# A change to a kernel

A Trainium2 kernel in raw Bass. Each change is traced through the code before it is run; then its result is given, and at the end why.

## The inputs

From the reference program:

~~~python
kernel_name = 'mk_early_fusion_embed_d1_tok_img512_r4_3cd7f2'
~~~

The reference program's inputs, by name, type and shape:

~~~text
x: float32 [8, 3, 224, 224]
x_txt: int32 [8, 512]
L0_tok_w: float32 [128, 768]
L0_tok_b: float32 [128]
L0_txt_w: float32 [50257, 128]
L0_attn_Wqkv: float32 [128, 384]
L0_attn_Wpos: float32 [128, 128]
L0_attn_u_bias: float32 [8, 16]
L0_attn_v_bias: float32 [8, 16]
L0_attn_Wproj: float32 [128, 128]
L0_attn_bproj: float32 [128]
L0_ffn_fc1_w: float32 [512, 128]
L0_ffn_fc1_b: float32 [512]
L0_ffn_fc2_w: float32 [64, 512]
L0_ffn_fc2_b: float32 [64]
~~~

## The kernel

This version passes the check below. Parts that the changes do not touch are left out, as marked.

~~~python
from contextlib import ExitStack
import concourse.bass as bass
from concourse import mybir
F32 = mybir.dt.float32
BF16 = mybir.dt.bfloat16
I32 = mybir.dt.int32
ALU = mybir.AluOpType
ACT = mybir.ActivationFunctionType
AXIS_X = mybir.AxisListType.X
BATCH = 8
CH = 128
HEADS = 8
DH = CH // HEADS
IMG = 196
TXT = 512
SEQ = IMG + TXT
TILES = 6
TP = SEQ // TILES
HALF = SEQ // 2
KP = 6
HID = 512
LOW = CH // 2
EPS = 1e-5
SCALE = DH**-0.5
GROUP = 4
ROWS = 120
STEPS = 6
SLOTS = 6
Q_PARTS = (0, 0, 0, 1, 1, 2)
K_PARTS = (0, 1, 2, 0, 1, 0)
PACKED = SLOTS * DH
EXTRA = 3
VW = 32
UNITS = HEADS // GROUP
def rows_of(t):
    return min(ROWS, SEQ - t * ROWS)
class Tally:
    def __init__(self, sem, per, before=0):
        self.sem, self.per, self.before, self.n = sem, per, before, 0
    def start(self, it):
        self.base, self.n = it * self.per + self.before, 0
    def inc(self, instruction):
        instruction.then_inc(self.sem, 1)
        self.n += 1
        return self.base + self.n
    def close(self):
        assert self.n == self.per, (self.n, self.per)
def alone(eng):
    eng.nop(nofuse=True)
def tiles3(ap, width):
    return ap[:, :, 0:3 * width].rearrange("p a (b c) -> p a b c", b=3)
def spread(ap, n):
    return ap.unsqueeze(2).broadcast_to([ap.shape[0], ap.shape[1], n])
def spread_to(ap, shape, axis):
    return ap.unsqueeze(axis).broadcast_to(shape)
SIDE = {"emb": 1, "emb_turn": 2, "norm_turn": 2, "proj": 4, "v": 2, "heads": 3, "back": 2, "out": 2,
        "low": 1, "fc1": 4, "fc2": 1}
HALF_TILES = TILES // 2
CHUNKS = HID // 128
LOWS = TILES // 2
SPLITS = (0, 1)
SPLIT_Q, SPLIT_K = SPLITS
SLOTS_U = STEPS * GROUP
SLOTS_B = UNITS * SLOTS_U
HALF_Q = STEPS // 2 * ROWS
STEPS_B = UNITS * STEPS
THIRD = 2 * GROUP
THIRDS_U = SLOTS_U // THIRD
THIRDS_B = UNITS * THIRDS_U
LEAD = 20
LAG = 2
PV_FROM = 2
COLS = 2 * ROWS
PAIR = 2
RAW_RING = 4
PAIRS_B = SLOTS_B // PAIR
SHIFT_RING = 3
EARLY_EMB, EARLY_TURN, EARLY_SQUARE = 4, 6, 14
FIN_STEPS = 8
PRESETS = RAW_RING + 2 * UNITS
AT_PROJ = (4, 5, 27, 29)
AT_HEADS = (9, 10, 11)
AT_BACK = (13, 14)
AT_OUT = (16, 17)
AT_LOW = 26
AT_FC1 = (28, 30, 32, 33)
AT_EMB = (34, 35)
AT_EMB_TURN = (36, 37)
AT_FC2 = (38, 39, 40, 41, 42, 43)
AT_V = (44, 45)
AT_NORM_TURN = (46, 47)
AT_FIRST = (6, 29)
AT_REST = (7, 30)
AT_SECOND = (8, 31)
AT_LAST = (9, 32)
AT_FIN_MEAN, AT_FIN_SQUARE, AT_FIN_VAR, AT_FIN_LOW = 18, 20, 22, 25
AT_GELU = 34
AT_MEAN, AT_SQUARE, AT_VAR = 38, 40, 42
def count(b, per, n):
    value = b * per + n
    return None if isinstance(value, int) and value <= 0 else value
def exists(b, n=0, per=1):
    return not isinstance(b, int) or 0 <= b * per + n < BATCH * per
def layer(nc, io, out):
    dram = {name: nc.dram_tensor("scratch_" + name, shape, dt, kind="Internal").ap() for name, shape, dt in (
        ("raw", (UNITS, GROUP, SEQ * (SEQ + 1)), F32),
    )}
    with ExitStack() as ctx:
        def sb(name, shape, dt=F32):
            return ctx.enter_context(nc.sbuf_tensor("s_" + name, shape, dt))
        def psum(name, shape, dt=F32):
            return ctx.enter_context(nc.psum_tensor(name, shape, dt))
        def sem(name):
            return ctx.enter_context(nc.semaphore(name))
# ... lines 115 to 175 left out
        ps_key = psum("ps_key", [128, 2, 512])
# ... lines 177 to 181 left out
        def three(width, bank=None):
            bank = ps_side[:] if bank is None else bank
            return bank[:, 0:3 * width].rearrange("p (b c) -> p b c", b=3)
# ... lines 185 to 194 left out
        pos_scored = sem("pos_scored")
        pos_read = sem("pos_read")
        key_scored = sem("key_scored")
        summed = sem("summed")
# ... lines 199 to 221 left out
        def reached(job, b, i=0):
            return count(b, SIDE[job], i + 1)
        block = ctx.enter_context(nc.Block())
        @block.sync
        def _(sp):
            def load_pack(dst, src, parts_of, g, at, arrived):
                for s, part in enumerate(parts_of):
                    sp.dma_start(dst[s * DH:(s + 1) * DH, :, at], src[g * GROUP * DH:(g + 1) * GROUP * DH, part, at]
                                 ).then_inc(arrived, 16)
            def load_q(b, g, half):
                used_by = SLOTS_U * (g - UNITS) + SLOTS_U // 2 * (half + 1)
                if (used := count(b, SLOTS_B, used_by)) is not None:
                    sp.wait_ge(key_scored, used)
                    alone(sp)
                sp.wait_ge(third_part, count(b, 2, 2))
                alone(sp)
                at = slice(0, HALF_Q) if half == 0 else slice(HALF_Q, SEQ)
                load_pack(q_pack[g], parts[SPLIT_Q], Q_PARTS, g, at, q_in[g][half])
            def load_k(b, g):
                if (used := count(b, SLOTS_B, SLOTS_U * (g - 1))) is not None:
                    sp.wait_ge(key_scored, used)
                    alone(sp)
                sp.wait_ge(third_part, count(b, 2, 3))
                alone(sp)
                load_pack(k_pack[g], parts[SPLIT_K], K_PARTS, g, slice(0, SEQ), k_in[g])
            def load_shifted(b, k):
                g, t = k // STEPS % UNITS, k % STEPS
                if (used := count(b, SLOTS_B, GROUP * (k - SHIFT_RING + 1))) is not None:
                    sp.wait_ge(turned, used)
                alone(sp)
                last = 2 * (k + (1 if t < STEPS - 1 else 0)) + 1
                for w in range(last - RAW_RING + 1, last + 1):
                    sp.wait_ge(raw_stored[w % RAW_RING], count(b, 16 * PAIRS_B // RAW_RING, 16 * (w // RAW_RING + 1)))
                    alone(sp)
                rows = dram["raw"][g, :, SEQ:SEQ * (SEQ + 1)].rearrange("h (n m) -> n h m", m=SEQ)
                sp.dma_start(shifted[k % SHIFT_RING][0:rows_of(t)], rows[t * ROWS:t * ROWS + rows_of(t)]
                             ).then_inc(shifted_in[k % SHIFT_RING], 16)
# ... lines 259 to 281 left out
            def batch(b):
                for k in range(STEPS_B):
                    if exists(b, (k + SHIFT_RING - 1) // STEPS, UNITS):
                        load_shifted(b, k + SHIFT_RING - 1)
                    if k == 0 and not (isinstance(b, int) and b == 0):
                        load_q(b, 1, 1)
                    if k == 1:
                        load_k(b, 1)
                    if k == 3 and exists(b + 1):
                        load_q(b + 1, 0, 0)
                    if k == 6 and exists(b + 1):
                        load_q(b + 1, 0, 1)
                    if k == 9 and exists(b + 1):
                        load_q(b + 1, 1, 0)
                        load_k(b + 1, 0)
# ... lines 297 to 302 left out
        def _(pool):
# ... lines 304 to 322 left out
            def keep_h(b):
                pool.wait_ge(emptied["emb_turn"], reached("emb_turn", b, 1))
                if (used := count(b, 1, 0)) is not None:
                    pool.wait_ge(h_moved, used)
                alone(pool)
                pool.tensor_copy(h_next[:], h[:]).then_inc(h_kept, 1)
            def move_h(b):
                pool.wait_ge(h_kept, count(b, 1, 1))
                if (used := count(b, 1, 0)) is not None:
                    pool.wait_ge(biased, used)
                alone(pool)
                pool.tensor_copy(h_now[:], h_next[:]).then_inc(h_moved, 1)
            def inverse_root(b, src, ready, dst, done):
                pool.wait_ge(ready, count(b, 1, 1))
                pool.tensor_tensor(dst[:], src[:], minus_half[:], ALU.pow).then_inc(done, 1)
            def spread_v(b, g):
                pool.wait_ge(emptied["v"], reached("v", b, 1))
                if (used := count(b, THIRDS_B, THIRDS_U * (g - 1))) is not None:
                    pool.wait_ge(weighed, used)
                alone(pool)
                pool.tensor_copy(v_ones[g][:, :, :, 0:DH],
                                 v_rows[:, :, g * GROUP * DH:(g + 1) * GROUP * DH]
                                 .rearrange("p j (h d) -> p j h d", h=GROUP)).then_inc(v_spread, 1)
            def add_bias(b):
                pool.wait_ge(h_moved, count(b, 1, 1))
                pool.tensor_tensor(fin_h[:], h_now[:], spread_to(b_proj[:], [TP, TILES, CH], 1),
                                   ALU.add).then_inc(biased, 1)
            def store_result(b):
                pool.wait_ge(result_ok, count(b, 1, 1))
                alone(pool)
                pool.dma_start(out[b].rearrange("(p j) c -> p j c", j=TILES), fin_h[:]
                               ).then_inc(result_stored, 16)
                pool.wait_ge(result_stored, count(b, 16, 16))
            def center(b):
                pool.wait_ge(mean_step, count(b, 2, 2))
                if (used := count(b, 1, -2)) is not None:
                    pool.wait_ge(low_ok, used)
                    pool.wait_ge(both_ok, used)
                pool.tensor_tensor(normed, h[:], spread(mean[:], CH), ALU.subtract).then_inc(centered_ok, 1)
            def normalize(b):
                inverse_root(b, var, var_ok, rstd, rstd_ok)
                pool.wait_ge(rstd_ok, count(b, 1, 1))
                pool.tensor_tensor(normed, normed, spread(rstd[:], CH), ALU.mult).then_inc(normed_ok, 1)
            def fin_center(b):
                pool.wait_ge(fin_step, count(b, FIN_STEPS, 5))
                pool.tensor_tensor(heads, fin_h[:], spread(fin_mean[:], CH), ALU.subtract
                                   ).then_inc(fin_centered, 1)
            def fin_normalize(b):
                inverse_root(b, fin_var, fin_var_ok, fin_rstd, fin_rstd_ok)
                pool.wait_ge(fin_rstd_ok, count(b, 1, 1))
                pool.tensor_tensor(normed, heads, spread(fin_rstd[:], CH), ALU.mult).then_inc(fin_normed, 1)
                pool.wait_ge(fin_normed, count(b, 1, 1))
                pool.tensor_tensor(fin_h[:], fin_h[:], normed, ALU.add).then_inc(both_ok, 1)
# ... lines 376 to 387 left out
            center(1)
            normalize(1)
            pool.wait_ge(finish_consts_in, 16 * 7)
            def batch(b):
                before, next_, after = exists(b - 1), exists(b + 1), exists(b + 2)
                if before:
                    add_bias(b - 1)
                move_h(b)
                if next_:
                    keep_h(b + 1)
                if after:
                    gather(b + 2)
                spread_v(b, 1)
                if before:
                    fin_center(b - 1)
                    fin_normalize(b - 1)
                if after:
                    center(b + 2)
                    normalize(b + 2)
                if before:
                    store_result(b - 1)
                if next_:
                    spread_v(b + 1, 0)
            batch(0)
            with pool.Fori(1, BATCH - 2) as b:
                batch(b)
            batch(BATCH - 2)
            batch(BATCH - 1)
            add_bias(BATCH - 1)
            fin_center(BATCH - 1)
            fin_normalize(BATCH - 1)
            store_result(BATCH - 1)
        @block.tensor
        def _(pe):
            side = {"emptied": None}
            def fill(job, b, i=0, bank=None):
                if bank is not None:
                    return bank
                if side["emptied"] is not None:
                    pe.wait_ge(*side["emptied"])
                side["emptied"] = (emptied[job], reached(job, b, i))
                return ps_side[:]
            def embed(b, half):
                if half == 0:
                    fill("emb", b)
                    pe.wait_ge(patches_in, count(b, 16, 16))
                for c in range(half * KP // 2, (half + 1) * KP // 2):
                    last = pe.matmul(ps_side[:, 0:IMG], tok_w[:, c, :], patches[:, c, :],
                                     start=(c == 0), stop=(c == KP - 1))
                if half == 1:
                    last.then_inc(filled["emb"], 1)
            def turn_embedding(b, a):
                fill("emb_turn", b, a)
                pe.wait_ge(emptied["emb"], reached("emb", b))
                alone(pe)
                for i in range(3):
                    j = 3 * a + i
                    n = (IMG - j + TILES - 1) // TILES
                    last = pe.transpose(three(CH)[0:n, i, :], emb_t[:, j:IMG:TILES], ident[:])
                last.then_inc(filled["emb_turn"], 1)
            def turn_normed(b, a):
                fill("norm_turn", b, a)
                pe.wait_ge(normed_ok, count(b, 1, 1))
                for i in range(3):
                    last = pe.transpose(three(TP)[:, i, :], normed[:, 3 * a + i, :], ident[0:TP, 0:TP])
                last.then_inc(filled["norm_turn"], 1)
            def project(b, i):
                fill("proj", b, i)
                pe.wait_ge(emptied["norm_turn"], reached("norm_turn", b, 1))
                m, a = i // 2, i % 2
                pe.matmul(ps_side[:, 0:HALF], w_qkv[:, m * CH:(m + 1) * CH],
                          normed_t[:, a * HALF:(a + 1) * HALF], start=True, stop=True).then_inc(filled["proj"], 1)
            def project_v(b, a):
                fill("v", b, a)
                pe.wait_ge(emptied["norm_turn"], reached("norm_turn", b, 1))
                for i in range(3):
                    last = pe.matmul(three(CH)[0:TP, i, :], normed_t[:, 3 * a + i:SEQ:TILES],
                                     w_qkv[:, 2 * CH:3 * CH], start=True, stop=True)
                last.then_inc(filled["v"], 1)
            def turn_heads(b, c, bank=None):
                bank = fill("heads", b, c, bank)
                pe.wait_ge(out_read, count(b, THIRDS_B, THIRDS_B))
                for i in range(2):
                    for g in range(UNITS):
                        at = (i * UNITS + g) * 128
                        last = pe.transpose(bank[0:TP, at:at + 128], out_t[g][:, 2 * c + i:SEQ:TILES], ident[:])
                last.then_inc(filled["heads"], 1)
            def turn_back(b, a, bank=None):
                bank = fill("back", b, a, bank)
                pe.wait_ge(emptied["heads"], reached("heads", b, 2))
                for i in range(3):
                    last = pe.transpose(three(TP, bank)[:, i, :], heads[:, 3 * a + i, :], ident[0:TP, 0:TP])
                last.then_inc(filled["back"], 1)
            def project_out(b, a, bank=None):
                bank = fill("out", b, a, bank)
                pe.wait_ge(emptied["back"], reached("back", b, 1))
                for i in range(3):
                    last = pe.matmul(three(CH, bank)[0:TP, i, :], heads_n[:, 3 * a + i, :], w_proj[:],
                                     start=True, stop=True)
                last.then_inc(filled["out"], 1)
            def turn_low(b, bank=None):
                bank = fill("low", b, 0, bank)
                pe.wait_ge(low_ok, count(b, 1, 1))
                alone(pe)
                for s in range(LOWS):
                    last = pe.transpose(bank[0:LOW, s * TP:(s + 1) * TP], low[:, s, :], ident[0:TP, 0:TP])
                last.then_inc(filled["low"], 1)
            def widen(b, c, bank=None):
                bank = fill("fc1", b, c, bank)
                pe.wait_ge(emptied["low"], reached("low", b))
                pe.matmul(bank[:, 0:LOWS * TP], w_up[:, c * 128:(c + 1) * 128], low_t[:],
                          start=True, stop=True).then_inc(filled["fc1"], 1)
            def narrow(b, i):
                s, half = i // 2, i % 2
                if i == 0:
                    fill("fc2", b)
                    pe.wait_ge(activated, count(b, 1, 1))
                for c in range(half * CHUNKS // 2, (half + 1) * CHUNKS // 2):
                    last = pe.matmul(ps_side[0:TP, s * LOW:(s + 1) * LOW], hidden[:, c, s * TP:(s + 1) * TP],
                                     fc2_t[:, c, :], start=(c == 0), stop=(c == CHUNKS - 1))
                if i == 2 * LOWS - 1:
                    last.then_inc(filled["fc2"], 1)
            def score_positions(b, n, bank=ps_pos, before=0):
                g, t, hh = n // SLOTS_U % UNITS, n // GROUP % STEPS, n % GROUP
                if t in (0, STEPS // 2) and hh == 0:
                    pe.wait_ge(q_in[g][t // (STEPS // 2)], count(b, 16 * SLOTS, 16 * SLOTS * (n // SLOTS_B + 1)))
                if (used := count(b, SLOTS_B, n - before)) is not None:
                    pe.wait_ge(pos_read, used)
                rows = rows_of(t)
                for a in range(2):
                    last = pe.matmul(bank[0:rows, a, 0:HALF], q_pack[g][:, hh, t * ROWS:t * ROWS + rows],
                                     pos_pack[:, g * GROUP + hh, a * HALF:(a + 1) * HALF], start=True, stop=True)
                last.then_inc(pos_scored, 1)
            def score_keys(b, n):
                g, t, hh = n // SLOTS_U, n // GROUP % STEPS, n % GROUP
                if t == 0 and hh == 0:
                    pe.wait_ge(k_in[g], count(b, 16 * SLOTS, 16 * SLOTS))
                if (used := count(b, SLOTS_B, n)) is not None:
                    pe.wait_ge(summed, used)
                rows = rows_of(t)
                for a in range(2):
                    last = pe.matmul(ps_key[0:rows, a, 0:HALF], q_pack[g][0:PACKED, hh, t * ROWS:t * ROWS + rows],
                                     k_pack[g][:, hh, a * HALF:(a + 1) * HALF], start=True, stop=True)
                last.then_inc(key_scored, 1)
            def turn(b, n):
                t, hh = n // GROUP % STEPS, n % GROUP
                rows = rows_of(t)
                pe.wait_ge(lowered, count(b, SLOTS_B, n + 1))
                if (used := count(b, SLOTS_B, n)) is not None:
                    pe.wait_ge(expd, used)
                for j in range(TILES):
                    last = pe.transpose(tiles3(ps_turn, ROWS)[0:TP, j // 3, j % 3, 0:rows],
                                        shifted[n // GROUP % SHIFT_RING][0:rows, hh, j:SEQ:TILES],
                                        ident[0:rows, 0:rows])
                last.then_inc(turned, 1)
            def weigh(b, m, j):
                u = m // THIRDS_U
                cols_ = rows_of(m * 2 % STEPS) + rows_of(m * 2 % STEPS + 1)
                if j == 0:
                    pe.wait_ge(expd, count(b, SLOTS_B, THIRD * (m + 1)))
                    if (used := count(b, THIRDS_B, m)) is not None:
                        pe.wait_ge(out_read, used)
                    pe.wait_ge(v_spread, count(b, UNITS, u + 1))
                for hh in range(GROUP):
                    last = pe.matmul(ps_out[hh * VW:(hh + 1) * VW, 0:cols_], v_ones[u % UNITS][:, j, hh, :],
                                     probs_t[m % 2][0:TP, hh, j, 0:cols_], start=(j == 0), stop=(j == TILES - 1))
                if j == TILES - 1:
                    last.then_inc(weighed, 1)
            def tail(b, n):
                if exists(b, n - LAG, SLOTS_B):
                    turn(b, n - LAG)
                j = n % THIRD - PV_FROM
                if 0 <= j < TILES and exists(b, n - THIRD, SLOTS_B):
                    weigh(b, n // THIRD - 1, j)
            def side_jobs(b, n):
                before, next_, after = exists(b - 1), exists(b + 1), exists(b + 2)
                if next_ and n in AT_PROJ:
                    project(b + 1, AT_PROJ.index(n))
                if before and n in AT_HEADS:
                    turn_heads(b - 1, AT_HEADS.index(n))
                if before and n in AT_BACK:
                    turn_back(b - 1, AT_BACK.index(n))
                if before and n in AT_OUT:
                    project_out(b - 1, AT_OUT.index(n))
                if after and n in AT_EMB:
                    embed(b + 2, AT_EMB.index(n))
                if after and n in AT_EMB_TURN:
                    turn_embedding(b + 2, AT_EMB_TURN.index(n))
                if before and n == AT_LOW:
                    turn_low(b - 1)
                if before and n in AT_FC1:
                    widen(b - 1, AT_FC1.index(n))
                if before and n in AT_FC2:
                    narrow(b - 1, AT_FC2.index(n))
                if next_ and n in AT_V:
                    project_v(b + 1, AT_V.index(n))
                if after and n in AT_NORM_TURN:
                    turn_normed(b + 2, AT_NORM_TURN.index(n))
            def batch(b):
                for n in range(SLOTS_B):
                    if exists(b, n + LEAD, SLOTS_B):
                        score_positions(b, n + LEAD)
                    score_keys(b, n)
                    tail(b, n)
                    side_jobs(b, n)
            pe.wait_ge(consts_in, 16 * 3)
            for half in range(2):
                embed(0, half)
            pe.wait_ge(more_consts_in, 16 * 5)
            for a in range(2):
                last = pe.matmul(ps_pos[:, a, 0:HALF], w_pos, pe_t[:, a * HALF:(a + 1) * HALF],
                                 start=True, stop=True)
            last.then_inc(pos_projected, 1)
            for a in range(2):
                turn_embedding(0, a)
            pe.wait_ge(no_bias, 1)
            pe.wait_ge(first_part, 1)
            for a in range(2):
                last = pe.matmul(ps_turn[0:HEADS, a, 0:HALF], v_less_u, rest[:, a * HALF:(a + 1) * HALF],
                                 start=True, stop=True)
            last.then_inc(bias_made, 1)
            pe.wait_ge(finish_consts_in, 16 * 7)
            pe.matmul(ps_key[0:LOW, 0, :], interp_t, fc1_t, start=True, stop=True).then_inc(up_done, 1)
            for a in range(2):
                turn_normed(0, a)
            for i in range(4):
                project(0, i)
            for a in range(2):
                project_v(0, a)
            pe.wait_ge(pos_in, 16 * (UNITS * SLOTS + EXTRA))
            pe.wait_ge(presets, PRESETS)
            pe.wait_ge(up_ok, 1)
            for n in range(LEAD):
                score_positions(0, n, (ps_pos, ps_key)[n % 2], before=1)
                if n in (EARLY_EMB, EARLY_EMB + 1):
                    embed(1, n - EARLY_EMB)
                if n in (EARLY_TURN, EARLY_TURN + 1):
                    turn_embedding(1, n - EARLY_TURN)
                if n >= LEAD - 2:
                    turn_normed(1, n - LEAD + 2)
            batch(0)
            with pe.Fori(1, BATCH - 2) as b:
                side["emptied"] = (emptied["norm_turn"], reached("norm_turn", b + 1, 1))
                batch(b)
            side["emptied"] = (emptied["norm_turn"], reached("norm_turn", BATCH - 1, 1))
            batch(BATCH - 2)
            batch(BATCH - 1)
            last_b = BATCH - 1
            for n in range(SLOTS_B, SLOTS_B + THIRD):
                tail(last_b, n)
            pe.wait_ge(summed, BATCH * SLOTS_B)
            for c in range(3):
                turn_heads(last_b, c, free[c])
            for a in range(2):
                turn_back(last_b, a, free[(3, 0)[a]])
            for a in range(2):
                project_out(last_b, a, free[1 + a])
            turn_low(last_b, free[3])
            for c in range(CHUNKS):
                widen(last_b, c, free[c])
            for c in range(CHUNKS):
                pe.wait_ge(activated, last_b + c + 1)
                for s in range(LOWS):
                    last = pe.matmul(free_fc2[s][0:TP, 0:LOW], hidden[:, c, s * TP:(s + 1) * TP],
                                     fc2_t[:, c, :], start=(c == 0), stop=(c == CHUNKS - 1))
            last.then_inc(filled["fc2"], 1)
        @block.scalar
        def _(act):
            def bias_embedding(b):
                act.wait_ge(filled["emb"], reached("emb", b))
                if (used := reached("emb_turn", b - 1, 1)) is not None:
                    act.wait_ge(filled["emb_turn"], used)
                act.activation(emb_t[:], ps_side[:, 0:IMG], ACT.Identity,
                               bias=cols[:, 0:1]).then_inc(emptied["emb"], 1)
            def square(b):
                act.wait_ge(centered_ok, count(b, 1, 1))
                act.activation(squares, normed, ACT.Square).then_inc(squared, 1)
            def take_normed(b, a):
                act.wait_ge(filled["norm_turn"], reached("norm_turn", b, a))
                if (used := count(b, 4, 0)) is not None:
                    act.wait_ge(filled["proj"], used)
                if (used := count(b, 2, 0)) is not None:
                    act.wait_ge(filled["v"], used)
                act.activation(normed_t[:].rearrange("c (p a b) -> c a b p", a=2, b=3)[:, a], three(TP),
                               ACT.Copy).then_inc(emptied["norm_turn"], 1)
            def take_projection(b, i):
                act.wait_ge(filled["proj"], reached("proj", b, i))
                if i == 0:
                    act.wait_ge(filled["norm_turn"], reached("norm_turn", b, 1))
                if i == 2:
                    if (used := count(b, 1, -1)) is not None:
                        act.wait_ge(fin_normed, used)
                m, a = i // 2, i % 2
                act.activation((q_x, k_x)[m][:, a * HALF:(a + 1) * HALF], ps_side[:, 0:HALF],
                               ACT.Copy).then_inc(emptied["proj"], 1)
            def first(b, t):
                if (used := count(b, 16 * SLOTS, 0)) is not None:
                    for packed in (q_in[0] + q_in[1], k_in)[t]:
                        act.wait_ge(packed, used)
                elif t == SPLIT_K:
                    act.wait_ge(pos_in, 16 * (UNITS * SLOTS + EXTRA))
                act.wait_ge(emptied["proj"], reached("proj", b, (1, 3)[t]))
                act.activation(parts[t][:, 0, :], (q_x, k_x)[t], ACT.Identity, bias=(cols[:, 1:2], 0.0)[t]
                               ).then_inc(first_part, 1)
            def second(b, t):
                act.wait_ge(rest_ok, count(b, 2, 1 + t + 1))
                act.activation(parts[t][:, 1, :], rest, ACT.Copy).then_inc(second_part, 1)
            def take_v(b, a):
                act.wait_ge(filled["v"], reached("v", b, a))
                if (used := count(b, UNITS, 0)) is not None:
                    act.wait_ge(v_spread, used)
                act.activation(v_rows[:, 3 * a:3 * a + 3, :], three(CH)[0:TP], ACT.Copy
                               ).then_inc(emptied["v"], 1)
            def take_back(b, a, bank=None):
                act.wait_ge(filled["back"], reached("back", b, a))
                act.activation(heads_n[:, 3 * a:3 * a + 3, :], three(TP, bank), ACT.Copy
                               ).then_inc(emptied["back"], 1)
            def fin_square(b):
                act.wait_ge(fin_centered, count(b, 1, 1))
                if exists(b + 2):
                    act.wait_ge(rest_ok, count(b, 2, 1 + 5))
                act.activation(normed, heads, ACT.Square).then_inc(fin_squared, 1)
            def take_low(b, bank=ps_side):
                act.wait_ge(filled["low"], reached("low", b))
                act.activation(low_t[:], bank[0:LOW, 0:LOWS * TP], ACT.Copy).then_inc(emptied["low"], 1)
            def gelu(b):
                act.wait_ge(emptied["fc1"], reached("fc1", b, 3))
                act.activation(hidden[:], hidden[:], ACT.Gelu).then_inc(activated, 1)
            def read_positions(b, n, bank=ps_pos):
                w, t, hh = n // PAIR, n // GROUP % STEPS, n % PAIR
                if hh == 0:
                    if (used := count(b, 16 * PAIRS_B // RAW_RING, 16 * (w // RAW_RING))) is not None:
                        act.wait_ge(raw_stored[w % RAW_RING], used)
                act.wait_ge(pos_scored, count(b, SLOTS_B, n + 1))
                rows = rows_of(t)
                act.activation(raw[w % RAW_RING][0:rows, hh, 1:SEQ + 1].rearrange("p (a n) -> p a n", a=2),
                               bank[0:rows, :, 0:HALF], ACT.Copy).then_inc(pos_read, 1)
            def store_raw(b, w):
                g, t, half = w // (2 * STEPS) % UNITS, w // 2 % STEPS, w % 2
                rows = dram["raw"][g].rearrange("h (n w) -> n h w", w=SEQ + 1)[t * ROWS:t * ROWS + rows_of(t)]
                act.wait_ge(pos_read, count(b, SLOTS_B, PAIR * (w + 1)))
                alone(act)
                act.dma_start(rows[:, PAIR * half:PAIR * (half + 1)], raw[w % RAW_RING][0:rows_of(t)]
                              ).then_inc(raw_stored[w % RAW_RING], 16)
            def exponentials(b, n):
                m, t, hh = n // THIRD, n // GROUP % STEPS, n % GROUP
                rows = rows_of(t)
                act.wait_ge(turned, count(b, SLOTS_B, n + 1))
                if n % THIRD == 0:
                    if (used := count(b, THIRDS_B, m - 1)) is not None:
                        act.wait_ge(weighed, used)
                at = t % 2 * ROWS
                act.activation(probs_t[m % 2][0:TP, hh, :, at:at + rows].rearrange("p (a b) n -> p a b n", a=2),
                               tiles3(ps_turn, ROWS)[0:TP, :, :, 0:rows], ACT.Exp, scale=SCALE).then_inc(expd, 1)
            def read_out(b, m):
                g, k = m // THIRDS_U % UNITS, m * 2 % STEPS
                cols_ = rows_of(k) + rows_of(k + 1)
                act.wait_ge(weighed, count(b, THIRDS_B, m + 1))
                if k == 0:
                    if (used := count(b, 3, 3 * (m // THIRDS_B))) is not None:
                        act.wait_ge(filled["heads"], used)
                act.activation(out_t[g][:, k * ROWS:k * ROWS + cols_], ps_out[:, 0:cols_],
                               ACT.Copy).then_inc(out_read, 1)
            def tail(b, n):
                if exists(b, n - LAG, SLOTS_B):
                    exponentials(b, n - LAG)
                if n % THIRD == 0 and exists(b, n - 2 * THIRD, SLOTS_B):
                    read_out(b, n // THIRD - 2)
            def side_jobs(b, n):
                before, next_, after = exists(b - 1), exists(b + 1), exists(b + 2)
                if next_ and n in AT_PROJ:
                    take_projection(b + 1, AT_PROJ.index(n))
                if next_ and n in AT_FIRST:
                    first(b + 1, AT_FIRST.index(n))
                if next_ and n in AT_SECOND:
                    second(b + 1, AT_SECOND.index(n))
                if before and n in AT_BACK:
                    take_back(b - 1, AT_BACK.index(n))
                if next_ and n in AT_V:
                    take_v(b + 1, AT_V.index(n))
                if after and n == AT_EMB[-1]:
                    bias_embedding(b + 2)
                if before and n == AT_FIN_SQUARE:
                    fin_square(b - 1)
                if before and n == AT_LOW:
                    take_low(b - 1)
                if after and n == AT_SQUARE:
                    square(b + 2)
                if before and n == AT_GELU:
                    gelu(b - 1)
                if after and n in AT_NORM_TURN:
                    take_normed(b + 2, AT_NORM_TURN.index(n))
            def batch(b):
                for n in range(SLOTS_B):
                    if exists(b, n + LEAD, SLOTS_B):
                        read_positions(b, n + LEAD)
                    tail(b, n)
                    if n % PAIR == PAIR - 1 and exists(b, n + LEAD, SLOTS_B):
                        store_raw(b, (n + LEAD) // PAIR)
                    side_jobs(b, n)
            act.wait_ge(consts_in, 16 * 3)
            bias_embedding(0)
            act.wait_ge(pos_projected, 1)
            pos_x = rest.rearrange("c (a n) -> c a n", a=2)
            act.activation(parts[1][:, 0, :].rearrange("c (a n) -> c a n", a=2), ps_pos[:, :, 0:HALF],
                           ACT.Copy)
            act.activation(pos_x, ps_pos[:, :, 0:HALF], ACT.Copy).then_inc(first_part, 1)
            act.wait_ge(rest_ok, 1)
            act.activation(parts[1][:, 1, :], pos_rest, ACT.Copy).then_inc(second_part, 1)
            act.wait_ge(bias_made, 1)
            act.activation(bias_x.rearrange("c (a n) -> c a n", a=2), ps_turn[0:HEADS, :, 0:HALF], ACT.Copy)
            act.activation(bias_parts[:, 0, :].rearrange("c (a n) -> c a n", a=2), ps_turn[0:HEADS, :, 0:HALF],
                           ACT.Copy).then_inc(bias_parted, 1)
            square(0)
            act.wait_ge(up_done, 1)
            act.activation(w_up[:], ps_key[0:LOW, 0, :], ACT.Copy, scale=0.5).then_inc(up_ok, 1)
            for a in range(2):
                take_normed(0, a)
            for i in range(2):
                take_projection(0, i)
            first(0, SPLIT_Q)
            second(0, SPLIT_Q)
            for i in range(2, 4):
                take_projection(0, i)
            first(0, SPLIT_K)
            second(0, SPLIT_K)
            for a in range(2):
                take_v(0, a)
            act.wait_ge(presets, PRESETS)
            for n in range(LEAD):
                read_positions(0, n, (ps_pos, ps_key)[n % 2])
                if n % PAIR == PAIR - 1:
                    store_raw(0, n // PAIR)
                if n == EARLY_EMB + 1:
                    bias_embedding(1)
                if n == EARLY_SQUARE:
                    square(1)
                if n >= LEAD - 2:
                    take_normed(1, n - LEAD + 2)
            batch(0)
            with act.Fori(1, BATCH - 2) as b:
                batch(b)
            batch(BATCH - 2)
            batch(BATCH - 1)
            last_b = BATCH - 1
            for n in range(SLOTS_B, SLOTS_B + THIRD + 1):
                tail(last_b, n)
            for a in range(2):
                take_back(last_b, a, free[(3, 0)[a]])
            fin_square(last_b)
            take_low(last_b, free[3])
            for c in range(CHUNKS):
                act.wait_ge(filled["fc1"], reached("fc1", last_b, c))
                act.activation(hidden[:, c, :], free[c][:, 0:LOWS * TP], ACT.Gelu,
                               bias=fc1_b[:, c:c + 1]).then_inc(activated, 1)
        @block.vector
        def _(dve):
            means = Tally(mean_step, 2)
            fin = Tally(fin_step, FIN_STEPS)
            def place_embedding(b, a):
                dve.wait_ge(gathered, count(b, 16 * TILES, 16 * TILES))
                dve.wait_ge(filled["emb_turn"], reached("emb_turn", b, a))
                whole = IMG // TILES
                if a == 0:
                    last = dve.tensor_copy(h[0:whole + 1, 0:3, :], three(CH)[0:whole + 1])
                else:
                    dve.tensor_copy(h[0:whole, 3:6, :], three(CH)[0:whole])
                    rest_tiles = IMG % TILES - 3
                    last = dve.tensor_copy(h[whole:whole + 1, 3:3 + rest_tiles, :],
                                           three(CH)[whole:whole + 1, 0:rest_tiles])
                last.then_inc(emptied["emb_turn"], 1)
            def means_of(b):
                means.start(b)
                dve.wait_ge(emptied["emb_turn"], reached("emb_turn", b, 1))
                m = means.inc(dve.reduce_sum(total[:], h[:], AXIS_X))
                dve.wait_ge(mean_step, m)
                means.inc(dve.tensor_scalar(mean[:], total[:], 1.0 / CH, None, ALU.mult))
                means.close()
            def variance(b):
                dve.wait_ge(squared, count(b, 1, 1))
                dve.reduce_sum(total[:], squares, AXIS_X).then_inc(var_step, 1)
                dve.wait_ge(var_step, count(b, 1, 1))
                dve.tensor_scalar(var[:], total[:], 1.0 / CH, EPS, ALU.mult, ALU.add).then_inc(var_ok, 1)
            def take_rest(b, t):
                dve.wait_ge(first_part, count(b, 2, 1 + t + 1))
                dve.wait_ge(third_part, count(b, 2, 1 + t))
                if t == SPLIT_K:
                    ins = dve.tensor_tensor(rest, k_x, parts[t][:, 0, :], ALU.subtract)
                else:
                    ins = dve.scalar_tensor_tensor(out=rest, in0=q_x, scalar=cols[:, 1:2], in1=parts[t][:, 0, :],
                                                   op0=ALU.add, op1=ALU.subtract)
                ins.then_inc(rest_ok, 1)
            def third(b, t):
                dve.wait_ge(second_part, count(b, 2, 1 + t + 1))
                dve.tensor_tensor(parts[t][:, 2, :], rest, parts[t][:, 1, :], ALU.subtract
                                  ).then_inc(third_part, 1)
            def divide_heads(b, c, bank=ps_side):
                if c == 0:
                    fin.start(b)
                if c > 0:
                    dve.wait_ge(emptied["heads"], reached("heads", b, c - 1))
                dve.wait_ge(filled["heads"], reached("heads", b, c))
                src = bank[0:TP].rearrange("p (x w) -> p x w", w=VW)
                m = fin.inc(dve.reciprocal(inv[:], src[:, :, DH]))
                dve.wait_ge(fin_step, m)
                dve.tensor_tensor(heads[:, 2 * c:2 * c + 2, :].rearrange("p j (x d) -> p (j x) d", d=DH),
                                  src[:, :, 0:DH], spread(inv[:], DH), ALU.mult).then_inc(emptied["heads"], 1)
            def add_projection(b, a, bank=None):
                dve.wait_ge(biased, count(b, 1, 1))
                dve.wait_ge(filled["out"], reached("out", b, a))
                dve.tensor_tensor(fin_h[:, 3 * a:3 * a + 3, :], fin_h[:, 3 * a:3 * a + 3, :],
                                  three(CH, bank)[0:TP], ALU.add).then_inc(emptied["out"], 1)
            def fin_means(b):
                dve.wait_ge(emptied["out"], reached("out", b, 1))
                m = fin.inc(dve.reduce_sum(fin_total[:], fin_h[:], AXIS_X))
                dve.wait_ge(fin_step, m)
                fin.inc(dve.tensor_scalar(fin_mean[:], fin_total[:], 1.0 / CH, None, ALU.mult))
            def fin_variance(b):
                dve.wait_ge(fin_squared, count(b, 1, 1))
                m = fin.inc(dve.reduce_sum(fin_total[:], normed, AXIS_X))
                dve.wait_ge(fin_step, m)
                dve.tensor_scalar(fin_var[:], fin_total[:], 1.0 / CH, EPS, ALU.mult, ALU.add
                                  ).then_inc(fin_var_ok, 1)
            def low_band(b):
                dve.wait_ge(fin_normed, count(b, 1, 1))
                y = normed.rearrange("p (s r) c -> p s r c", r=2)
                m = fin.inc(dve.tensor_tensor(pairs, y[:, :, 0, :], y[:, :, 1, :], ALU.add))
                dve.wait_ge(fin_step, m)
                z = pairs.rearrange("p s (c e) -> p s c e", e=2)
                dve.tensor_tensor(low[:], z[:, :, :, 0], z[:, :, :, 1], ALU.add).then_inc(low_ok, 1)
            def take_fc1(b, c):
                dve.wait_ge(filled["fc1"], reached("fc1", b, c))
                dve.tensor_scalar(hidden[:, c, :], ps_side[:, 0:LOWS * TP], fc1_b[:, c:c + 1], None,
                                  ALU.add).then_inc(emptied["fc1"], 1)
            def result(b, banks=None):
                dve.wait_ge(filled["fc2"], reached("fc2", b))
                if banks is None:
                    last = dve.tensor_tensor(delta[:], ps_side[0:TP, 0:LOWS * LOW].rearrange(
                        "p (s c) -> p s c", s=LOWS), spread_to(fc2_b[:], [TP, LOWS, LOW], 1), ALU.add)
                else:
                    for s in range(LOWS):
                        last = dve.tensor_tensor(delta[:, s, :], banks[s][0:TP, 0:LOW], fc2_b[:], ALU.add)
                last.then_inc(emptied["fc2"], 1)
                dve.wait_ge(emptied["fc2"], reached("fc2", b))
                dve.wait_ge(low_ok, count(b, 1, 1))
                m = fin.inc(dve.scalar_tensor_tensor(out=delta[:], in0=low[:], scalar=-0.5, in1=delta[:],
                                                     op0=ALU.mult, op1=ALU.add))
                dve.wait_ge(fin_step, m)
                dve.wait_ge(both_ok, count(b, 1, 1))
                for r in range(2):
                    quads = fin_h[:].rearrange("p (s r) c -> p s r c", r=2)[:, :, r, :].rearrange(
                        "p s (c e) -> p s c e", e=2)
                    change = delta[:].unsqueeze(3).broadcast_to([TP, LOWS, LOW, 2])
                    last = dve.scalar_tensor_tensor(out=quads, in0=change, scalar=0.5, in1=quads,
                                                    op0=ALU.mult, op1=ALU.add)
                last.then_inc(result_ok, 1)
                fin.close()
            def sum_and_lower(b, n):
                k, t, hh = n // GROUP, n // GROUP % STEPS, n % GROUP
                rows, tile = rows_of(t), shifted[k % SHIFT_RING]
                if hh == 0:
                    dve.wait_ge(shifted_in[k % SHIFT_RING],
                                count(b, 16 * STEPS_B // SHIFT_RING, 16 * (k // SHIFT_RING + 1)))
                dve.wait_ge(key_scored, count(b, SLOTS_B, n + 1))
                alone(dve)
                both = tile[0:rows, hh, :].rearrange("p (a n) -> p a n", a=2)
                dve.tensor_tensor_reduce(out=both, in0=ps_key[0:rows, :, 0:HALF], in1=both, scale=1.0,
                                         scalar=-3.0e38, op0=ALU.add, op1=ALU.max,
                                         accum_out=top[0:rows, hh:hh + 1]).then_inc(summed, 1)
                dve.wait_ge(summed, count(b, SLOTS_B, n + 1))
                dve.tensor_scalar(tile[0:rows, hh, :], tile[0:rows, hh, :], top[0:rows, hh:hh + 1], None,
                                  ALU.subtract).then_inc(lowered, 1)
            def side_jobs(b, n):
                before, next_, after = exists(b - 1), exists(b + 1), exists(b + 2)
                if next_ and n in AT_REST:
                    take_rest(b + 1, AT_REST.index(n))
                if next_ and n in AT_LAST:
                    third(b + 1, AT_LAST.index(n))
                if before and n in AT_HEADS:
                    divide_heads(b - 1, AT_HEADS.index(n))
                if before and n in AT_OUT:
                    add_projection(b - 1, AT_OUT.index(n))
                if before and n == AT_FIN_MEAN:
                    fin_means(b - 1)
                if before and n == AT_FIN_VAR:
                    fin_variance(b - 1)
                if after and n in AT_EMB_TURN:
                    place_embedding(b + 2, AT_EMB_TURN.index(n))
                if before and n == AT_FIN_LOW:
                    low_band(b - 1)
                if after and n == AT_MEAN:
                    means_of(b + 2)
                if before and n in AT_FC1:
                    take_fc1(b - 1, AT_FC1.index(n))
                if after and n == AT_VAR:
                    variance(b + 2)
                if before and n == AT_FC2[-1]:
                    result(b - 1)
            def batch(b):
                for n in range(SLOTS_B):
                    sum_and_lower(b, n)
                    side_jobs(b, n)
# ... lines 990 to 1032 left out
def position_table(np):
    pos = np.arange(SEQ, dtype=np.float32)[:, None]
    div = np.exp(np.arange(0, CH, 2, dtype=np.float32) * (-np.log(np.float32(10000.0)) / np.float32(CH)))
    ang = pos * div
    return np.stack([np.sin(ang), np.cos(ang)], axis=-1).reshape(SEQ, CH).T
def interpolation(np):
    pos = np.linspace(0.0, 1.0, CH, dtype=np.float32) * np.float32(LOW - 1)
    i0 = np.clip(np.floor(pos).astype(np.int32), 0, LOW - 2)
    w = pos - i0.astype(np.float32)
    m = np.zeros((CH, LOW), np.float32)
    m[np.arange(CH), i0] = np.float32(1.0) - w
    m[np.arange(CH), i0 + 1] += w
    return m
def by_head(np, bias):
    columns = np.zeros((UNITS, DH, GROUP, HEADS), np.float32)
    for head in range(HEADS):
        columns[head // GROUP, :, head % GROUP, head] = np.asarray(bias)[head]
    return columns.reshape(CH, HEADS)
def channel_first(np, a):
    a = np.asarray(a)
    return a.reshape(*a.shape[:-1], UNITS, GROUP, DH).swapaxes(-1, -2).reshape(a.shape)
def kernel(**inputs):
# ... lines 1055 to 1088 left out
    io = {name: nc.dram_tensor(name, a.shape, mybir.dt.from_np(a.dtype), kind="ExternalInput").ap()
          for name, a in arrays.items()}
    out = nc.dram_tensor("out", (BATCH, SEQ, CH), F32, kind="ExternalOutput").ap()
# ... lines 1092 to 1094 left out
~~~

## The check

Each version is built for the chip and then run in the instruction-level simulator with its race detector on. The run must end, and the outputs must be finite and agree with the reference within bounds. A version can fail by a data race, a semaphore race, a deadlock, NaN or inf, wrong values, a read of memory that it has not written, or a refusal by the build. The simulator fills memory that was never written with NaN and refuses most reads of bytes that still belong to an earlier tile.

## Change 1, to the kernel above

~~~diff
--- before.py
+++ after.py
@@ -585,10 +585,14 @@
                     turn_normed(b + 2, AT_NORM_TURN.index(n))
             def batch(b):
                 for n in range(SLOTS_B):
+                    score_keys(b, n)
+                    if exists(b, n - LAG, SLOTS_B):
+                        turn(b, n - LAG)
                     if exists(b, n + LEAD, SLOTS_B):
                         score_positions(b, n + LEAD)
-                    score_keys(b, n)
-                    tail(b, n)
+                    j = n % THIRD - PV_FROM
+                    if 0 <= j < TILES and exists(b, n - THIRD, SLOTS_B):
+                        weigh(b, n // THIRD - 1, j)
                     side_jobs(b, n)
             pe.wait_ge(consts_in, 16 * 3)
             for half in range(2):
@@ -625,6 +629,7 @@
                     turn_embedding(1, n - EARLY_TURN)
                 if n >= LEAD - 2:
                     turn_normed(1, n - LEAD + 2)
+            pe.wait_ge(pos_read, LEAD)
             batch(0)
             with pe.Fori(1, BATCH - 2) as b:
                 side["emptied"] = (emptied["norm_turn"], reached("norm_turn", b + 1, 1))
@@ -779,9 +784,9 @@
                     take_normed(b + 2, AT_NORM_TURN.index(n))
             def batch(b):
                 for n in range(SLOTS_B):
+                    tail(b, n)
                     if exists(b, n + LEAD, SLOTS_B):
                         read_positions(b, n + LEAD)
-                    tail(b, n)
                     if n % PAIR == PAIR - 1 and exists(b, n + LEAD, SLOTS_B):
                         store_raw(b, (n + LEAD) // PAIR)
                     side_jobs(b, n)
~~~

### Trace

1. Hunks in order:
- PE `batch`: the per-slot order becomes `score_keys(n)`, `turn(n-2)`, `score_positions(n+20)`, `weigh`, `side_jobs`. It touches ps_key, ps_turn, ps_pos, ps_out and the semaphores `key_scored`, `turned`, `pos_scored`, `weighed`.
- PE prologue: adds `pe.wait_ge(pos_read, LEAD)`, value 20.
- ACT `batch`: `tail(n)` now precedes `read_positions(n+20)`. It touches ps_turn, probs_t, ps_out, ps_pos and raw.

2. Inlined guards. Old `tail` held `exists(b, n - LAG, SLOTS_B)` then turn, and `j = n % THIRD - PV_FROM` with `exists(b, n - THIRD, SLOTS_B)` then weigh. The inlined text keeps both. In batch 0 at n=0,1 the turn is skipped. With symbolic b, turn(-2) uses count 48b-2+1, as `tail` would give. Each semaphore still gets the same increments per batch. The closing loop for n=48..55 still calls `tail`, which is still defined.

3. Does score_keys(0,0) overwrite ps_key before ACT has read early positions? Early slots alternate `(ps_pos, ps_key)[n % 2]`; slot 19 uses ps_key. At n=0 `count(0,48,0)` is None, so `summed` gives no wait. Formerly score_positions(0,20) supplied `pos_read >= 20`. The added wait supplies 20, which ACT's 20th early read increments. The WAR is closed. The up-projection in ps_key was released by `up_ok` earlier.

4. Can that wait stall? ACT reaches slot 19 after `take_normed(1,0)` at n=18, fed by PE's `turn_normed(1,0)` at n=18. PE has then issued position 19 and turn_normed(1,1), so nothing ACT needs lies behind the new wait.

5. Operands of score_keys. q_pack halves are awaited only in score_positions. Keys n=0 and 12 of group 0 were covered by early positions 0 and 12; n=24 by position 24 in iteration 4; n=36 by position 36 in iteration 16. For batch b+1, positions 0 and 12 run in iterations 28 and 40 of b. `k_in[g]` is waited inside score_keys itself. Covered.

6. PSUM reuse. ps_key: score_keys(n) waits `summed >= 48b+n`, incremented by the DVE reduce that read slot n-1. ps_turn: turn(n-2) waits `expd >= 48b+n-2`, the read of slot n-3. ps_pos: score_positions(n+20) waits `pos_read >= 48b+n+20`. None borrowed its order from the moved neighbour.

7. Is there a cycle between PE and ACT? Middle trip n=10: PE keys(10) needs summed 10; turn(8) needs lowered 9 and expd 8 (ACT iteration 9); position 30 needs pos_read 30, from ACT iteration 9. ACT iteration 10 first needs turned 9, from PE turn(8), then pos_scored 31, from PE position 30. Both engines now use the same order, so there is no backward edge.

8. weigh at n=10: m=0, j=0 waits expd 8, slots 0..7, whose last is ACT iteration 9. read_out(0) at n=16 waits weighed 1, produced at PE n=15. At m=1, n=18, weigh needs out_read 1, from ACT n=16. exponentials(16) at n=18 waits weighed 1. All satisfied by earlier trips.

9. DVE and SP. sum_and_lower(n) with n=4k needs shifted tile k, which for t<5 needs raw pairs through 2k+3, positions through 4k+7. Before keys(n), positions through n+19 are issued and stored through about n+19 minus a pair. For tile 3, `turned >= 4` comes from turn(3) at iteration 5, before keys(12). load_k(b+1,0) follows load_shifted(b,11), needing turned 36 and third_part from n=32; both precede keys(b+1,0). No cycle.

10. Memory released indirectly. load_q(b+1,0,0) waits key_scored 48b+12; now positions through at least 48b+30 precede that key, well past slots 0..11. Raw DRAM rows for batch b+1 are first stored at ACT n=29, after ACT waited on turned 48b+28, well beyond tile 0's load. Raw ring reuse still waits raw_stored. The ordering margins exceed the one-slot move.

11. Boundaries and side jobs. In batch 7, positions stop at n=28 while turns continue, on both engines alike. ACT's side job n runs after pos_scored and turned of n, which PE issues before its side job n; PE's next fill waits on the previous job. The final `summed >= 384` wait remains before `free` banks. Their declaration is left out, but ACT's last position read precedes exponentials whose `expd` PE awaits.

12. Forecast: the riskiest new access is score_keys(0,0) writing ps_key ahead of position 20; `pe.wait_ge(pos_read, LEAD)` closes it. The cross-engine waits stay acyclic, so a pass is expected.

Verdict before the run: it passes the check (chance of passing: 92 in 100).

### Result

The version passed the check.

## Why change 1 passed

A near version failed with a data race:

~~~text
PsumBankConflict: PSUM bank conflict (core 0): PE WRITE(ps_key) and the earlier Activation READ(ps_key) both use PSUM bank 2, partitions 0-31, and nothing orders them: the earlier instruction is Activation instruction #52 and engine PE is only synchronized with Activation instructions through #51.
Prior Instruction I-5432 : ACT Activation wait:S[pos_scored]>=20 out=[dt.float32@s_raw1_set+710:[[1418, 120], [1, 708]]] in=[dt.float32@ps_key_set:[[1024, 120], [512, 2], [1, 354]], 0, 1, 0] func=ActivationFunctionType.Copy  update:S[pos_read]++1
[cut]
~~~

From that version to this one:

~~~diff
--- before.py
+++ after.py
@@ -630,4 +630,5 @@
                 if n >= LEAD - 2:
                     turn_normed(1, n - LEAD + 2)
+            pe.wait_ge(pos_read, LEAD)
             batch(0)
             with pe.Fori(1, BATCH - 2) as b:
~~~

The weakest place is the first `score_keys(b, n)` of `batch(0)`. The early loop alternates `(ps_pos, ps_key)[n % 2]`, so slot 19 sits in `ps_key` until ACT copies it out. `count(0, 48, 0)` is `None`, so `score_keys(0, 0)` gets no `summed` wait. The last early position waits only for `pos_read >= 18` (`before=1`). In the passing kernel `score_positions(0, 20)` came first and waited for `pos_read >= 20`; this change moves it behind the keys. `pe.wait_ge(pos_read, LEAD)` restores that 20.

The near version differs only by lacking this line. Its message names the ACT read of `ps_key` under `wait:S[pos_scored]>=20`, which is slot 19, against a PE write of `ps_key`, with PE synchronized only through #51. That #51 is likely `take_normed(1, 0)`, whose `emptied` increment `turn_normed(1, 1)` awaits. The PE write is likely `score_keys(0, 0)`; the message gives no id for it.

The deciding rule is in the message and in the Trainium skill's PSUM page: two engines on one bank and quadrant must be ordered. Later keys wait for `summed`. PE and ACT both put turn or exponential before position, so their waits form no cycle.

On a chip. No chip run of this version is shown, and a pass in the simulator leaves that open.

The trace in hindsight. The forecast was right. Step 3 decided it: no `summed` wait at the first key, 20 formerly supplied by position 20, 20 now supplied by the added line. The near run confirms that pair. Step 6 is false in "None borrowed its order from the moved neighbour": `score_keys(0, 0)` has no `summed` wait and did borrow `pos_read >= 20` from `score_positions(0, 20)`, as step 3 says. The other counts recompute: expd 8 from ACT iteration 9, weighed 1 at n=15, pair 2k+3, turned 36, key_scored 48b+12 with positions through 48b+30, and turned 48b+28 at n=29. The pass settles, for the simulator, the doubts over stalls in steps 4, 7 and 9 and over the left-out `free` declaration in step 11.

To carry over. When a reordering puts a PSUM writer ahead of a neighbour on the same engine, check its first trip, where `count` returns `None`: the neighbour's wait may have been the only one covering a prologue's last read of that bank.
